# A change to a kernel

A Trainium2 kernel in raw Bass for eight cores. Each change is traced through the code before it is run; then its result is given, and at the end why.

## The inputs

From the reference program:

~~~python
kernel_name = 'mk_prb_d1_jaxref_4096_41db02'
def setup_inputs(seed: int = 0):
    np.random.seed(seed)
    _w = jnp.asarray
    def _L0_attn_setup():
        import math
        import jax, jax.numpy as jnp
        import numpy as np
        IN_F, OUT_F, HID = (4096, 4096, 4096)
        WINDOW, STRIPES = (6, 3)
        def make_sparse_mask(n_in=IN_F, n_out=OUT_F, window=WINDOW, stripes=STRIPES):
            m = np.zeros((n_in, n_out), dtype=np.float32)
            stride = int(math.sqrt(n_in))
            for k in range(stripes):
                ps = stride * k
                for i in range(0, n_in, window):
                    m[ps + i:ps + i + window, i:i + window] = 1.0
            mb = m.astype(bool)
            return jnp.asarray((mb | mb.T).astype(np.float32))
        key = jax.random.key(seed)
        k1, k2, k3, k4 = jax.random.split(key, 4)
        scale = 1.0 / math.sqrt(IN_F)
        x = jax.random.normal(k1, (8, 768, IN_F), dtype=jnp.float32)
        w1 = jax.random.normal(k2, (HID, IN_F), dtype=jnp.float32) * scale
        w2 = jax.random.normal(k3, (OUT_F, HID), dtype=jnp.float32) * scale
        b2 = jax.random.normal(k4, (OUT_F,), dtype=jnp.float32) * scale
        return {'x': x, 'w1': w1, 'w2': w2, 'b2': b2, 'sparse_mask': make_sparse_mask()}
    _L0_attn_in = _L0_attn_setup()
    def _L0_ffn_setup():
        import jax, jax.numpy as jnp
        import numpy as np
        HIDDEN = 4096
        SPARSITY_RATIO = 0.1
        BLOCK_SIZE = max(1, int(HIDDEN * SPARSITY_RATIO * 2))
        def _block_diag_mask(h: int, block_size: int) -> jnp.ndarray:
            idx = jnp.arange(h) // block_size
            return idx[:, None] == idx[None, :]
        key = jax.random.key(seed)
        kx, kw = jax.random.split(key)
        x = jax.random.normal(kx, (8, 2048, HIDDEN), dtype=jnp.float32)
        mask = _block_diag_mask(HIDDEN, BLOCK_SIZE)
        eye = jnp.eye(HIDDEN, dtype=jnp.float32)
        W = eye + 0.1 * jax.random.normal(kw, (HIDDEN, HIDDEN), dtype=jnp.float32)
        W = W * mask.astype(jnp.float32) + eye * (~mask).astype(jnp.float32)
        return {'x': x, 'W': W, 'mask': mask}
    _L0_ffn_in = _L0_ffn_setup()
    _d = {
        "L0_attn_x": _L0_attn_in["x"],
        "L0_attn_w1": _L0_attn_in["w1"],
        "L0_attn_w2": _L0_attn_in["w2"],
        "L0_attn_b2": _L0_attn_in["b2"],
        "L0_attn_sparse_mask": _L0_attn_in["sparse_mask"],
        "L0_ffn_W": _L0_ffn_in["W"],
        "L0_ffn_mask": _L0_ffn_in["mask"],
    }
    _x0 = _d["L0_attn_x"]
    _d["L0_attn_x"] = jax.random.normal(jax.random.fold_in(jax.random.key(seed), 1), (2, 4096, 4096), dtype=_x0.dtype)
    del _x0
    return _d
~~~

## The kernel

This version passes the check below.

~~~python
import numpy as np
import concourse.bass as bass
import concourse.mybir as mybir
from concourse.bass_utils import run_bass_kernel_spmd
from contextlib import ExitStack
F32 = mybir.dt.float32
BF16 = mybir.dt.bfloat16
U8 = mybir.dt.uint8
AF = mybir.ActivationFunctionType
ALU = mybir.AluOpType
AX = mybir.AxisListType
NT = 8192
D = 4096
TS = 512
SC = 32
RC = 64
EPS = 1e-5
NB = 8
EARLY = 6
XS = 8
NQ = 8
NGR = RC // 4
UB = 7
NEGM, EX2E, MSQ, VAR, SD, RSTD, NMR, TOT = 0, 4, 8, 12, 16, 20, 24, 28
def build_program():
    nc = bass.Bass("TRN2", target_bir_lowering=False)
    x_in = nc.dram_tensor("x_in", [RC, 128, D], F32, kind="ExternalInput").ap()
    xres_in = nc.dram_tensor("xres_in", [NT, TS], F32, kind="ExternalInput").ap()
    w1_in = nc.dram_tensor("w1_in", [NB, 128, SC * 512], F32, kind="ExternalInput").ap()
    w2_in = nc.dram_tensor("w2_in", [128, SC * TS], F32, kind="ExternalInput").ap()
    b2_in = nc.dram_tensor("b2_in", [128, TS], F32, kind="ExternalInput").ap()
    sm_in = nc.dram_tensor("sm_in", [D, TS], F32, kind="ExternalInput").ap()
    W_in = nc.dram_tensor("W_in", [128, SC * TS], F32, kind="ExternalInput").ap()
    fm_in = nc.dram_tensor("fm_in", [128, SC * TS], U8, kind="ExternalInput").ap()
    perm_in = nc.dram_tensor("perm_in", [128, 128], F32, kind="ExternalInput").ap()
    diag_in = nc.dram_tensor("diag_in", [128, 96], F32, kind="ExternalInput").ap()
    out_t = nc.dram_tensor("out_t", [NT, TS], F32, kind="ExternalOutput").ap()
    with ExitStack() as es:
        E = es.enter_context
        Ab = E(nc.sbuf_tensor("Ab", [128, SC * TS], BF16))
        WmT = E(nc.sbuf_tensor("WmT", [128, SC * TS], BF16))
        w2T = E(nc.sbuf_tensor("w2T", [128, SC * TS], BF16))
        w1r = E(nc.sbuf_tensor("w1r", [128, 8 * 2048], BF16))
        xi = E(nc.sbuf_tensor("xi", [128, 2 * D], BF16))
        aux = E(nc.sbuf_tensor("aux", [128, 6 * TS], F32))
        acc = E(nc.sbuf_tensor("acc", [128, TS], F32))
        csA = E(nc.sbuf_tensor("csA", [128, TS], F32))
        csW = E(nc.sbuf_tensor("csW", [128, TS], F32))
        b2B = E(nc.sbuf_tensor("b2B", [128, TS], F32))
        ta = E(nc.sbuf_tensor("ta", [128, 2 * TS], F32))
        Tq = E(nc.sbuf_tensor("Tq", [128, 1024], F32))
        S = E(nc.sbuf_tensor("S", [128, 1024], F32))
        yb = E(nc.sbuf_tensor("yb", [128, 6 * TS], F32))
        tb = E(nc.sbuf_tensor("tb", [128, 2 * TS], F32))
        tv = E(nc.sbuf_tensor("tv", [128, 2 * TS], F32))
        perm = E(nc.sbuf_tensor("perm", [128, 128], BF16))
        diag = E(nc.sbuf_tensor("diag", [128, 96], F32))
        ones = E(nc.sbuf_tensor("ones", [128, 128], F32))
        onesb = E(nc.sbuf_tensor("onesb", [128, 128], BF16))
        R = E(nc.sbuf_tensor("R", [128, 32], F32))
        Rr = E(nc.sbuf_tensor("Rr", [128, 32], F32))
        R3 = E(nc.sbuf_tensor("R3", [128, 96], BF16))
        Pd = E(nc.sbuf_tensor("Pd", [128, 96], F32))
        stt = E(nc.sbuf_tensor("stt", [128, 3 * 36], F32))
        ps = [E(nc.psum_tensor(f"ps{i}", [128, 512], F32)) for i in range(8)]
        allsems = []
        def sem(name):
            s = E(nc.semaphore("sm_" + name))
            allsems.append(s)
            return s
        c_ld = [sem(f"c_ld{i}") for i in range(3)]
        w2_ld = [sem(f"w2_ld{i}") for i in range(8)]
        w1_ld = [sem(f"w1_ld{i}") for i in range(8)]
        sm_ld = [sem(f"sm_ld{i}") for i in range(6)]
        x_ld = [sem(f"x_ld{i}") for i in range(XS)]
        W_ld = [sem(f"W_ld{i}") for i in range(3)]
        fm_ld = [sem(f"fm_ld{i}") for i in range(3)]
        xr_ld = [sem(f"xr_ld{i}") for i in range(6)]
        stored = [sem(f"stored{i}") for i in range(6)]
        w1_used = sem("w1_used")
        a_mm = sem("a_mm")
        unit_mm = sem("unit_mm")
        sumw_mm = sem("sumw_mm")
        small_mm = sem("small_mm")
        a_ev = sem("a_ev")
        acc_op = sem("acc_op")
        ones_set = sem("ones_set")
        x_sum = sem("x_sum")
        xsq_read = sem("xsq_read")
        chain = sem("chain")
        r3_set = sem("r3_set")
        var_set = sem("var_set")
        st_set = sem("st_set")
        y_ev = sem("y_ev")
        f_ev = sem("f_ev")
        small_ev = sem("small_ev")
        x_sq = sem("x_sq")
        y_raw = sem("y_raw")
        sumw_ev = sem("sumw_ev")
        sd_set = sem("sd_set")
        prep_a = sem("prep_a")
        prep_b = sem("prep_b")
        prep_v = sem("prep_v")
        gelu_done = sem("gelu_done")
        w_mask = sem("w_mask")
        u_a = sem("u_a")
        u_op = sem("u_op")
        pre_v = sem("pre_v")
        pre_g = sem("pre_g")
        nums = [s.num for s in allsems]
        assert max(nums) - min(nums) + 1 == len(nums), "sems not contiguous"
        nc.gpsimd.sem_clear(range(min(nums), max(nums) + 1))
        nc.all_engine_barrier()
        w2T32 = w2T.ap().rearrange("p (c t) -> p c t", t=TS)
        Ab32 = Ab.ap().rearrange("p (c t) -> p c t", t=TS)
        WmT32 = WmT.ap().rearrange("p (c t) -> p c t", t=TS)
        w1s = w1r.ap().rearrange("p (s d c) -> p s d c", s=8, c=512)
        fms = aux.ap().bitcast(BF16)
        xsq = w1r.ap()[:, 8192:16384].bitcast(F32)
        def xt(j):
            s = j % XS
            if s < 2:
                return xi[:, s * D:(s + 1) * D]
            if s < 4:
                return w1r[:, (s - 2) * D:(s - 1) * D]
            return w2T[:, (s - 4) * D:(s - 3) * D]
        def xc(j, c):
            return xt(j).rearrange("p (h k l) -> p h k l", h=8, l=4)[:, c // 4, :, c % 4]
        def x_count(j):
            return 16 * (j // XS + 1)
        def auxs(k):
            return aux[:, (k % 6) * TS:(k % 6 + 1) * TS]
        def ybs(i):
            return yb[:, (i % 6) * TS:(i % 6 + 1) * TS]
        def two(buf, i):
            return buf[:, (i % 2) * TS:(i % 2 + 1) * TS]
        def st(g, at, n=4):
            return stt[:, (g % 3) * 36 + at:(g % 3) * 36 + at + n]
        def sti(i, at):
            return st(i // 4, at + i % 4, 1)
        pieces = [(b, q) for q in range(8) for b in (0, 1)] + [
            (b, q) for b in range(2, NB) for q in range(8)]
        piece_no = {p: n for n, p in enumerate(pieces)}
        used_at = {n: n + 1 for n in range(64)}
        used_at[14], used_at[13] = 14, 15
        def y_unit(i):
            return i if i < EARLY else 2 * i
        def f_unit(i):
            return EARLY + i if i < EARLY else 2 * i + 1
        def unit_bank(u):
            return ps[u % UB]
        def group_at(i, c):
            for g in range(2, NGR):
                if (i, c) == ((9, 16) if g == 2 else (13, 8) if g == 3 else (4 * g, 24)):
                    return g
            return None
        def group_small(g):
            return 1 + g
        def tensor_program(t):
            def bank_free(u):
                v = u - UB
                if v < 0:
                    t.wait_ge(a_ev, 28 + max(0, u - 3))
                elif v < EARLY:
                    t.wait_ge(y_raw, v + 1)
                elif v < 2 * EARLY:
                    t.wait_ge(f_ev, v - EARLY + 1)
                elif v % 2 == 0:
                    t.wait_ge(y_ev, v // 2 - EARLY + 1)
                else:
                    t.wait_ge(f_ev, v // 2 + 1)
            def y_product(i):
                bank_free(y_unit(i))
                if i == EARLY:
                    t.wait_ge(sumw_ev, 1)
                t.wait_ge(x_ld[i % XS], x_count(i))
                for c in range(SC):
                    if i == 0 and c >= 28:
                        t.wait_ge(a_ev, c + 1)
                    m = t.matmul(unit_bank(y_unit(i))[:, :], xc(i, c),
                                 Ab32[:, c, :], start=(c == 0), stop=(c == SC - 1))
                m.then_inc(unit_mm, 1)
            def f_product(i):
                bank_free(f_unit(i))
                for c in range(SC):
                    m = t.matmul(unit_bank(f_unit(i))[:, :], xc(i, c),
                                 WmT32[:, c, :], start=(c == 0), stop=(c == SC - 1))
                    if group_at(i, c) is not None:
                        group_product(group_at(i, c))
                m.then_inc(unit_mm, 1)
            def w_sum(c):
                if c == 0:
                    bank_free(2 * EARLY)
                m = t.matmul(unit_bank(2 * EARLY)[:, :], onesb[:, :], WmT32[:, c, :],
                             start=(c == 0), stop=(c == SC - 1))
                if c == SC - 1:
                    m.then_inc(sumw_mm, 1)
            def group_product(g):
                t.wait_ge(small_ev, group_small(g))
                t.wait_ge(r3_set, g + 1)
                if g == 0:
                    t.wait_ge(c_ld[2], 16)
                t.matmul(ps[7][:, 0:96], perm[:, :], R3[:, :],
                         start=True, stop=True).then_inc(small_mm, 1)
            for q in range(6):
                for dd in range(4):
                    d = 4 * q + dd
                    for b in (0, 1):
                        n = piece_no[b, q]
                        t.wait_ge(w1_ld[n % 8], 16 * (n // 8 + 1))
                        t.wait_ge(w2_ld[q], 16)
                        for j in range(4):
                            i = t.matmul(ps[b * 4 + j][:, :],
                                         w1s[:, n % 8, dd, j * 128:(j + 1) * 128],
                                         w2T32[:, d, :], start=(d == 0), stop=False)
                        if dd == 3:
                            i.then_inc(w1_used, 1)
            for b in range(NB):
                for q in range(6 if b < 2 else 0, 8):
                    n = piece_no[b, q]
                    t.wait_ge(w1_ld[n % 8], 16 * (n // 8 + 1))
                    t.wait_ge(w2_ld[q], 16)
                    for dd in range(4):
                        d = 4 * q + dd
                        for j in range(4):
                            if d == 0:
                                t.wait_ge(a_ev, 4 * (b - 2) + j + 1)
                            i = t.matmul(ps[(b % 2) * 4 + j][:, :],
                                         w1s[:, n % 8, dd, j * 128:(j + 1) * 128],
                                         w2T32[:, d, :], start=(d == 0), stop=(d == SC - 1))
                            if d == SC - 1:
                                i.then_inc(a_mm, 1)
                            elif dd == 3 and j == 3:
                                i.then_inc(w1_used, 1)
            y_product(0)
            y_product(1)
            t.wait_ge(acc_op, SC)
            t.wait_ge(ones_set, 2)
            t.matmul(ps[7][:, :], ones[:, :], acc[:, :],
                     start=True, stop=True).then_inc(small_mm, 1)
            for i in range(2, EARLY):
                y_product(i)
            group_product(0)
            for c in range(SC):
                if c % 4 == 0:
                    t.wait_ge(w_mask, c // 4 + 1)
                w_sum(c)
                for i in range(EARLY):
                    if c == 0:
                        bank_free(f_unit(i))
                    m = t.matmul(unit_bank(f_unit(i))[:, :], xc(i, c),
                                 WmT32[:, c, :], start=(c == 0), stop=(c == SC - 1))
                    if c == SC - 1:
                        m.then_inc(unit_mm, 1)
                if c == 24:
                    group_product(1)
            for i in range(EARLY, RC):
                y_product(i)
                f_product(i)
        def vector_program(v):
            ops = [0]
            def a_evacuate(k):
                v.wait_ge(a_mm, k + 1)
                v.wait_ge(sm_ld[k % 6], 16 * (k // 6 + 1))
                v.tensor_tensor(Ab32[:, k, :], ps[(k // 4 % 2) * 4 + k % 4][:, :], auxs(k),
                                ALU.mult).then_inc(a_ev, 1)
            def a_accumulate(k):
                v.wait_ge(a_ev, k + 1)
                if k == 0:
                    v.tensor_copy(acc[:, :], Ab32[:, 0, :]).then_inc(acc_op, 1)
                else:
                    v.wait_ge(acc_op, k)
                    v.tensor_tensor(acc[:, :], acc[:, :], Ab32[:, k, :],
                                    ALU.add).then_inc(acc_op, 1)
            def sums(src, dst, read):
                v.tensor_reduce(dst, src.rearrange("p (h k l) -> p k h l", h=8, l=4),
                                AX.XY, ALU.add).then_inc(read, 1)
            def squares_sum(j):
                v.wait_ge(x_sq, j + 1)
                sums(xsq, S[:, 512 + (j % 4) * 128:512 + (j % 4 + 1) * 128], xsq_read)
            def x_sums(j):
                v.wait_ge(x_ld[j % XS], x_count(j))
                sums(xt(j), S[:, (j % 4) * 128:(j % 4 + 1) * 128], x_sum)
            def statistics(j):
                squares_sum(j)
                x_sums(j)
            def step(i):
                ops[0] += 1
                i.then_inc(chain, 1)
            def after():
                v.wait_ge(chain, ops[0])
            def group_first(g):
                v.wait_ge(xsq_read, 4 * g + 4)
                v.wait_ge(x_sum, 4 * g + 4)
                step(v.transpose(Tq[:, :], S[:, :]))
                after()
                step(v.tensor_reduce(R[:, :], Tq.ap().rearrange("p (b k) -> p b k", k=32),
                                     AX.X, ALU.add))
                after()
                R8 = R.ap().rearrange("p (b j) -> p b j", j=4)
                Rr8 = Rr.ap().rearrange("p (b j) -> p b j", j=4)
                R38 = R3.ap().rearrange("p (b x j) -> p b x j", x=3, j=4)
                if g >= 1:
                    v.wait_ge(small_mm, group_small(g - 1) + 1)
                step(v.tensor_copy(R38[:, :, 0, :], R8))
                after()
                step(v.tensor_tensor(Rr8, R8, R38[:, :, 0, :], ALU.subtract))
                after()
                step(v.tensor_copy(R38[:, :, 1, :], Rr8))
                after()
                v.tensor_tensor(R38[:, :, 2, :], Rr8, R38[:, :, 1, :],
                                ALU.subtract).then_inc(r3_set, 1)
            def group_second(g):
                if g == 0:
                    v.wait_ge(c_ld[1], 16)
                v.wait_ge(small_mm, group_small(g) + 1)
                v.tensor_tensor(Pd[:, :], ps[7][:, 0:96], diag[:, :],
                                ALU.mult).then_inc(small_ev, 1)
                v.wait_ge(small_ev, group_small(g) + 1)
                if g >= 3:
                    v.wait_ge(prep_v, 4 * (g - 2))
                    v.wait_ge(prep_b, 4 * (g - 2))
                    v.wait_ge(gelu_done, 4 * (g - 2))
                step(v.tensor_reduce(st(g, TOT, 8), Pd.ap().rearrange("p (b k) -> p b k", k=12),
                                     AX.X, ALU.add))
                after()
                step(v.tensor_scalar(st(g, NEGM), st(g, TOT), -1.0 / D, None, ALU.mult))
                step(v.tensor_scalar(st(g, EX2E), st(g, TOT + 4), 1.0 / D, EPS,
                                     ALU.mult, ALU.add))
                after()
                step(v.tensor_tensor(st(g, MSQ), st(g, NEGM), st(g, NEGM), ALU.mult))
                after()
                v.tensor_tensor(st(g, VAR), st(g, EX2E), st(g, MSQ),
                                ALU.subtract).then_inc(var_set, 1)
                v.wait_ge(sd_set, g + 1)
                step(v.reciprocal(st(g, RSTD), st(g, SD)))
                after()
                v.tensor_tensor(st(g, NMR), st(g, NEGM), st(g, RSTD),
                                ALU.mult).then_inc(st_set, 1)
            def y_evacuate(i):
                v.wait_ge(unit_mm, y_unit(i) + 1)
                v.wait_ge(u_op, i + 1)
                v.tensor_tensor(ybs(i), unit_bank(y_unit(i))[:, :], ybs(i),
                                ALU.add).then_inc(y_ev, 1)
            def f_evacuate(i):
                v.wait_ge(unit_mm, f_unit(i) + 1)
                v.wait_ge(st_set, i // 4 + 1)
                if i < EARLY:
                    v.wait_ge(xr_ld[i % 6], 16)
                else:
                    v.wait_ge(pre_g, i + 1)
                v.scalar_tensor_tensor(auxs(i), unit_bank(f_unit(i))[:, :], sti(i, RSTD),
                                       auxs(i), ALU.mult, ALU.add).then_inc(f_ev, 1)
            v.memset(ones[:, :], 1.0).then_inc(ones_set, 1)
            v.memset(onesb[:, :], 1.0).then_inc(ones_set, 1)
            for b in range(NB):
                for j in range(4):
                    a_evacuate(4 * b + j)
                for j in range(4):
                    a_accumulate(4 * b + j)
            for j in range(4):
                statistics(j)
            group_first(0)
            statistics(4)
            statistics(5)
            group_second(0)
            statistics(6)
            statistics(7)
            group_first(1)
            group_second(1)
            for i in range(EARLY):
                f_evacuate(i)
            y_evacuate(6)
            statistics(8)
            f_evacuate(6)
            y_evacuate(7)
            statistics(9)
            f_evacuate(7)
            statistics(10)
            statistics(11)
            group_first(2)
            for i in range(8, RC):
                j = i + 4
                if i % 4 == 0:
                    if j < RC:
                        squares_sum(j)
                    group_second(i // 4)
                    if j < RC:
                        x_sums(j)
                    y_evacuate(i)
                else:
                    y_evacuate(i)
                    if i % 4 == 1:
                        f_evacuate(i - 1)
                    if j < RC:
                        statistics(j)
                        if j % 4 == 3:
                            group_first(j // 4)
                    f_evacuate(i)
        def scalar_program(s):
            def square(j):
                s.wait_ge(x_ld[j % XS], x_count(j))
                if j == 0:
                    s.wait_ge(a_mm, 32)
                else:
                    s.wait_ge(xsq_read, j)
                s.activation(xsq, xt(j), AF.Square).then_inc(x_sq, 1)
            def raw(i):
                s.wait_ge(unit_mm, i + 1)
                s.activation(ybs(i), unit_bank(i)[:, :], AF.Identity).then_inc(y_raw, 1)
            def root(g):
                s.wait_ge(var_set, g + 1)
                s.activation(st(g, SD), st(g, VAR), AF.Sqrt).then_inc(sd_set, 1)
            def prepare(i):
                s.wait_ge(st_set, i // 4 + 1)
                if i == 0:
                    s.wait_ge(c_ld[0], 16)
                if i < EARLY:
                    if i >= 2:
                        s.wait_ge(u_a, i - 1)
                    s.activation(two(ta, i), csA[:, :], AF.Identity,
                                 scale=sti(i, NEGM)).then_inc(prep_a, 1)
                else:
                    s.wait_ge(pre_g, i - 5)
                    s.activation(ybs(i), csA[:, :], AF.Identity, scale=sti(i, NEGM))
                if i >= 2:
                    s.wait_ge(u_op, i - 1)
                s.activation(two(tb, i), b2B[:, :], AF.Identity,
                             scale=sti(i, SD)).then_inc(prep_b, 1)
                if i >= EARLY:
                    prepare_w(i)
            def prepare_w(i):
                if i == 0:
                    s.wait_ge(sumw_ev, 1)
                if i >= 2:
                    s.wait_ge(pre_v, i - 1)
                s.activation(two(tv, i), csW[:, :], AF.Identity,
                             scale=sti(i, NMR)).then_inc(prep_v, 1)
            def gelu(i):
                if i < EARLY:
                    s.wait_ge(u_op, i + 1)
                else:
                    s.wait_ge(y_ev, i - EARLY + 1)
                s.activation(ybs(i), ybs(i), AF.Gelu, scale=sti(i, RSTD)).then_inc(gelu_done, 1)
            def column_sums_a():
                s.wait_ge(small_mm, 1)
                s.activation(csA[:, :], ps[7][:, :], AF.Identity).then_inc(small_ev, 1)
            def column_sums_w():
                s.wait_ge(sumw_mm, 1)
                s.activation(csW[:, :], unit_bank(2 * EARLY)[:, :],
                             AF.Identity).then_inc(sumw_ev, 1)
            square(0)
            raw(0)
            square(1)
            raw(1)
            column_sums_a()
            square(2)
            raw(2)
            square(3)
            raw(3)
            square(4)
            raw(4)
            square(5)
            raw(5)
            square(6)
            root(0)
            prepare(0)
            prepare(1)
            square(7)
            root(1)
            column_sums_w()
            prepare_w(0)
            prepare_w(1)
            gelu(0)
            gelu(1)
            prepare(2)
            prepare(3)
            prepare_w(2)
            prepare_w(3)
            gelu(2)
            gelu(3)
            prepare(4)
            prepare(5)
            square(8)
            prepare_w(4)
            prepare_w(5)
            gelu(4)
            gelu(5)
            prepare(6)
            gelu(6)
            square(9)
            prepare(7)
            gelu(7)
            square(10)
            square(11)
            square(12)
            for i in range(8, RC):
                if i % 4 == 0:
                    root(i // 4)
                    prepare(i)
                    if i + 5 < RC:
                        square(i + 5)
                    gelu(i)
                    prepare(i + 1)
                else:
                    gelu(i)
                    if i % 4 < 3:
                        prepare(i + 1)
                    if i + 5 < RC:
                        square(i + 5)
        def gpsimd_program(g_):
            def w1_load(n):
                b, q = pieces[n]
                if n >= 8:
                    released(n - 8)
                g_.dma_start(out=w1r[:, (n % 8) * 2048:(n % 8 + 1) * 2048],
                             in_=w1_in[b, :, q * 2048:(q + 1) * 2048]
                             ).then_inc(w1_ld[n % 8], 16)
            def released(n):
                b, q = pieces[n]
                if q == 7:
                    g_.wait_ge(a_mm, 4 * (b + 1))
                else:
                    whole = [m for m in range(64) if pieces[m][1] != 7]
                    order = sorted(whole, key=lambda m: used_at[m])
                    g_.wait_ge(w1_used, order.index(n) + 1)
            def x_load(j):
                if j >= XS:
                    g_.wait_ge(unit_mm, f_unit(j - XS) + 1)
                    g_.wait_ge(x_sum, j - XS + 1)
                    g_.wait_ge(x_sq, j - XS + 1)
                elif j >= 4:
                    g_.wait_ge(a_mm, 32)
                elif j >= 2:
                    released(52 + 2 * j)
                    released(53 + 2 * j)
                g_.dma_start(out=xt(j), in_=x_in[j, :, :]).then_inc(x_ld[j % XS], 16)
            def w_load(q):
                if q < 3:
                    g_.wait_ge(a_ev, 32)
                else:
                    g_.wait_ge(w_mask, q - 2)
                g_.dma_start(out=fms[:, (q % 3) * 2048:(q % 3 + 1) * 2048],
                             in_=fm_in[:, q * 2048:(q + 1) * 2048]
                             ).then_inc(fm_ld[q % 3], 16)
                g_.dma_start(out=WmT[:, q * 2048:(q + 1) * 2048],
                             in_=W_in[:, q * 2048:(q + 1) * 2048]
                             ).then_inc(W_ld[q % 3], 16)
            def mask(q):
                g_.wait_ge(W_ld[q % 3], 16 * (q // 3 + 1))
                g_.wait_ge(fm_ld[q % 3], 16 * (q // 3 + 1))
                w = WmT[:, q * 2048:(q + 1) * 2048]
                g_.tensor_tensor(w, w, fms[:, (q % 3) * 2048:(q % 3 + 1) * 2048],
                                 ALU.mult).then_inc(w_mask, 1)
            def bias(i):
                if i < EARLY:
                    g_.wait_ge(y_raw, i + 1)
                    g_.wait_ge(prep_a, i + 1)
                    g_.tensor_tensor(ybs(i), ybs(i), two(ta, i), ALU.add).then_inc(u_a, 1)
                    g_.wait_ge(u_a, i + 1)
                g_.wait_ge(prep_b, i + 1)
                g_.tensor_tensor(ybs(i), ybs(i), two(tb, i), ALU.add).then_inc(u_op, 1)
            def add_w(i):
                if i < EARLY:
                    g_.wait_ge(f_ev, i + 1)
                else:
                    g_.wait_ge(xr_ld[i % 6], 16 * (i // 6 + 1))
                g_.wait_ge(prep_v, i + 1)
                g_.tensor_tensor(auxs(i), auxs(i), two(tv, i), ALU.add).then_inc(pre_v, 1)
            def add_gelu(i):
                g_.wait_ge(gelu_done, i + 1)
                g_.wait_ge(pre_v, i + 1)
                g_.tensor_tensor(auxs(i), auxs(i), ybs(i), ALU.add).then_inc(pre_g, 1)
            for q in range(8):
                g_.dma_start(out=w2T[:, q * 2048:(q + 1) * 2048],
                             in_=w2_in[:, q * 2048:(q + 1) * 2048]).then_inc(w2_ld[q], 16)
                w1_load(2 * q)
                w1_load(2 * q + 1)
            for n in range(16, 64):
                w1_load(n)
            x_load(0)
            g_.dma_start(out=perm[:, :], in_=perm_in[:, :]).then_inc(c_ld[2], 16)
            for j in range(1, XS):
                x_load(j)
            w_load(0)
            w_load(1)
            w_load(2)
            for q in range(NQ):
                mask(q)
                if q + 3 < NQ:
                    w_load(q + 3)
            for i in range(4):
                bias(i)
            for j in range(8, 8 + EARLY):
                x_load(j)
            for i in range(4):
                add_w(i)
                add_gelu(i)
            bias(4)
            bias(5)
            for i in (4, 5):
                add_w(i)
                add_gelu(i)
            for i in (6, 7):
                bias(i)
                add_w(i)
                add_gelu(i)
                x_load(i + 8)
            for i in range(8, RC):
                if i % 4 == 0:
                    bias(i)
                    add_w(i)
                add_gelu(i)
                if i % 4 < 3:
                    bias(i + 1)
                    add_w(i + 1)
                if i + 8 < RC:
                    x_load(i + 8)
        def sync_program(sy):
            def mask_load(k):
                if k >= 6:
                    sy.wait_ge(a_ev, k - 5)
                sy.dma_start(out=auxs(k), in_=sm_in[k * 128:(k + 1) * 128, :]
                             ).then_inc(sm_ld[k % 6], 16)
            def residual_load(i):
                if i < 6:
                    sy.wait_ge(w_mask, (7, 7, 8, 8, 6, 6)[i])
                else:
                    sy.wait_ge(stored[i % 6], 16 * (i // 6))
                sy.dma_start(out=auxs(i), in_=xres_in[i * 128:(i + 1) * 128, :]
                             ).then_inc(xr_ld[i % 6], 16)
            def store(i):
                if i < EARLY:
                    sy.wait_ge(pre_g, i + 1)
                else:
                    sy.wait_ge(f_ev, i + 1)
                sy.dma_start(out=out_t[i * 128:(i + 1) * 128, :], in_=auxs(i)
                             ).then_inc(stored[i % 6], 16)
            sy.wait_ge(w1_used, 6)
            for k in range(SC):
                mask_load(k)
            sy.dma_start(out=b2B[:, :], in_=b2_in[:, :]).then_inc(c_ld[0], 16)
            sy.dma_start(out=diag[:, :], in_=diag_in[:, :]).then_inc(c_ld[1], 16)
            for i in range(6):
                residual_load(i)
            for i in range(RC):
                store(i)
                if i + 6 < RC:
                    residual_load(i + 6)
            for i in range(6):
                sy.wait_ge(stored[i], 16 * ((RC - 1 - i) // 6 + 1))
        with nc.Block() as block:
            block.tensor(tensor_program)
            block.vector(vector_program)
            block.scalar(scalar_program)
            block.gpsimd(gpsimd_program)
            block.sync(sync_program)
    return nc
def kernel(L0_attn_x, L0_attn_w1, L0_attn_w2, L0_attn_b2, L0_attn_sparse_mask,
           L0_ffn_W, L0_ffn_mask):
    x = np.ascontiguousarray(np.asarray(L0_attn_x, dtype=np.float32)).reshape(NT, D)
    w1 = np.asarray(L0_attn_w1, dtype=np.float32)
    w2 = np.asarray(L0_attn_w2, dtype=np.float32)
    b2 = np.asarray(L0_attn_b2, dtype=np.float32)
    sm = np.asarray(L0_attn_sparse_mask, dtype=np.float32)
    Wf = np.asarray(L0_ffn_W, dtype=np.float32)
    fm = np.asarray(L0_ffn_mask).astype(np.uint8)
    xT = np.ascontiguousarray(x.reshape(RC, 128, 8, 4, 128).transpose(0, 4, 2, 1, 3)
                              ).reshape(RC, 128, D)
    w1T = np.ascontiguousarray(w1.reshape(SC, 128, NB, 512).transpose(2, 1, 0, 3)
                               ).reshape(NB, 128, SC * 512)
    def chunked(rows):
        return np.ascontiguousarray(rows.reshape(TS, SC, 128).transpose(2, 1, 0)
                                    ).reshape(128, SC * TS)
    p = np.arange(128)
    perm = (p[:, None] % 32 == p[None, :] % 32).astype(np.float32)
    diag = (p[:, None] // 32 == np.arange(96)[None, :] % 4).astype(np.float32)
    nc = build_program()
    in_maps = []
    for c in range(8):
        cs = c * TS
        in_maps.append({
            "x_in": xT,
            "xres_in": np.ascontiguousarray(x[:, cs:cs + TS]),
            "w1_in": w1T,
            "w2_in": chunked(w2[cs:cs + TS, :]),
            "b2_in": np.ascontiguousarray(np.broadcast_to(b2[cs:cs + TS], (128, TS))),
            "sm_in": np.ascontiguousarray(sm[:, cs:cs + TS]),
            "W_in": chunked(Wf[cs:cs + TS, :]),
            "fm_in": chunked(fm[cs:cs + TS, :]),
            "perm_in": perm,
            "diag_in": diag,
        })
    res = run_bass_kernel_spmd(nc, in_maps, core_ids=list(range(8)))
    out = np.concatenate([np.asarray(r["out_t"], dtype=np.float32)
                          for r in res.results], axis=1)
    return out.reshape(2, 4096, 4096)
~~~

## The check

Each version is built for the chip and then run in the instruction-level simulator with its race detector on. The run must end, and the outputs must be finite and agree with the reference within bounds. A version can fail by a data race, a semaphore race, a deadlock, NaN or inf, wrong values, a read of memory that it has not written, or a refusal by the build. The simulator fills memory that was never written with NaN and refuses most reads of bytes that still belong to an earlier tile.

## Change 1, to the kernel above

~~~diff
--- before.py
+++ after.py
@@ -56,7 +56,6 @@
         perm = E(nc.sbuf_tensor("perm", [128, 128], BF16))
         diag = E(nc.sbuf_tensor("diag", [128, 96], F32))
         ones = E(nc.sbuf_tensor("ones", [128, 128], F32))
-        onesb = E(nc.sbuf_tensor("onesb", [128, 128], BF16))
         R = E(nc.sbuf_tensor("R", [128, 32], F32))
         Rr = E(nc.sbuf_tensor("Rr", [128, 32], F32))
         R3 = E(nc.sbuf_tensor("R3", [128, 96], BF16))
@@ -80,10 +79,10 @@
         w1_used = sem("w1_used")
         a_mm = sem("a_mm")
         unit_mm = sem("unit_mm")
-        sumw_mm = sem("sumw_mm")
         small_mm = sem("small_mm")
         a_ev = sem("a_ev")
         acc_op = sem("acc_op")
+        accw_op = sem("accw_op")
         ones_set = sem("ones_set")
         x_sum = sem("x_sum")
         xsq_read = sem("xsq_read")
@@ -96,7 +95,6 @@
         small_ev = sem("small_ev")
         x_sq = sem("x_sq")
         y_raw = sem("y_raw")
-        sumw_ev = sem("sumw_ev")
         sd_set = sem("sd_set")
         prep_a = sem("prep_a")
         prep_b = sem("prep_b")
@@ -155,7 +153,7 @@
                     return g
             return None
         def group_small(g):
-            return 1 + g
+            return 1 + g if g < 2 else 2 + g
         def tensor_program(t):
             def bank_free(u):
                 v = u - UB
@@ -171,8 +169,6 @@
                     t.wait_ge(f_ev, v // 2 + 1)
             def y_product(i):
                 bank_free(y_unit(i))
-                if i == EARLY:
-                    t.wait_ge(sumw_ev, 1)
                 t.wait_ge(x_ld[i % XS], x_count(i))
                 for c in range(SC):
                     if i == 0 and c >= 28:
@@ -188,13 +184,6 @@
                     if group_at(i, c) is not None:
                         group_product(group_at(i, c))
                 m.then_inc(unit_mm, 1)
-            def w_sum(c):
-                if c == 0:
-                    bank_free(2 * EARLY)
-                m = t.matmul(unit_bank(2 * EARLY)[:, :], onesb[:, :], WmT32[:, c, :],
-                             start=(c == 0), stop=(c == SC - 1))
-                if c == SC - 1:
-                    m.then_inc(sumw_mm, 1)
             def group_product(g):
                 t.wait_ge(small_ev, group_small(g))
                 t.wait_ge(r3_set, g + 1)
@@ -235,7 +224,7 @@
             y_product(0)
             y_product(1)
             t.wait_ge(acc_op, SC)
-            t.wait_ge(ones_set, 2)
+            t.wait_ge(ones_set, 1)
             t.matmul(ps[7][:, :], ones[:, :], acc[:, :],
                      start=True, stop=True).then_inc(small_mm, 1)
             for i in range(2, EARLY):
@@ -244,7 +233,6 @@
             for c in range(SC):
                 if c % 4 == 0:
                     t.wait_ge(w_mask, c // 4 + 1)
-                w_sum(c)
                 for i in range(EARLY):
                     if c == 0:
                         bank_free(f_unit(i))
@@ -256,6 +244,11 @@
                     group_product(1)
             for i in range(EARLY, RC):
                 y_product(i)
+                if i == 7:
+                    t.wait_ge(accw_op, SC)
+                    t.wait_ge(small_ev, 3)
+                    t.matmul(ps[7][:, :], ones[:, :], acc[:, :],
+                             start=True, stop=True).then_inc(small_mm, 1)
                 f_product(i)
         def vector_program(v):
             ops = [0]
@@ -272,6 +265,15 @@
                     v.wait_ge(acc_op, k)
                     v.tensor_tensor(acc[:, :], acc[:, :], Ab32[:, k, :],
                                     ALU.add).then_inc(acc_op, 1)
+            def w_accumulate(c):
+                v.wait_ge(w_mask, c // 4 + 1)
+                if c == 0:
+                    v.wait_ge(small_mm, 1)
+                    v.tensor_copy(acc[:, :], WmT32[:, 0, :]).then_inc(accw_op, 1)
+                else:
+                    v.wait_ge(accw_op, c)
+                    v.tensor_tensor(acc[:, :], acc[:, :], WmT32[:, c, :],
+                                    ALU.add).then_inc(accw_op, 1)
             def sums(src, dst, read):
                 v.tensor_reduce(dst, src.rearrange("p (h k l) -> p k h l", h=8, l=4),
                                 AX.XY, ALU.add).then_inc(read, 1)
@@ -352,7 +354,6 @@
                 v.scalar_tensor_tensor(auxs(i), unit_bank(f_unit(i))[:, :], sti(i, RSTD),
                                        auxs(i), ALU.mult, ALU.add).then_inc(f_ev, 1)
             v.memset(ones[:, :], 1.0).then_inc(ones_set, 1)
-            v.memset(onesb[:, :], 1.0).then_inc(ones_set, 1)
             for b in range(NB):
                 for j in range(4):
                     a_evacuate(4 * b + j)
@@ -367,10 +368,14 @@
             statistics(6)
             statistics(7)
             group_first(1)
+            for c in range(12):
+                w_accumulate(c)
             group_second(1)
             for i in range(EARLY):
                 f_evacuate(i)
             y_evacuate(6)
+            for c in range(12, SC):
+                w_accumulate(c)
             statistics(8)
             f_evacuate(6)
             y_evacuate(7)
@@ -412,6 +417,10 @@
                 s.wait_ge(var_set, g + 1)
                 s.activation(st(g, SD), st(g, VAR), AF.Sqrt).then_inc(sd_set, 1)
             def prepare(i):
+                prepare_y(i)
+                if i >= EARLY:
+                    prepare_w(i)
+            def prepare_y(i):
                 s.wait_ge(st_set, i // 4 + 1)
                 if i == 0:
                     s.wait_ge(c_ld[0], 16)
@@ -427,11 +436,9 @@
                     s.wait_ge(u_op, i - 1)
                 s.activation(two(tb, i), b2B[:, :], AF.Identity,
                              scale=sti(i, SD)).then_inc(prep_b, 1)
-                if i >= EARLY:
-                    prepare_w(i)
             def prepare_w(i):
                 if i == 0:
-                    s.wait_ge(sumw_ev, 1)
+                    s.wait_ge(small_ev, 4)
                 if i >= 2:
                     s.wait_ge(pre_v, i - 1)
                 s.activation(two(tv, i), csW[:, :], AF.Identity,
@@ -446,9 +453,8 @@
                 s.wait_ge(small_mm, 1)
                 s.activation(csA[:, :], ps[7][:, :], AF.Identity).then_inc(small_ev, 1)
             def column_sums_w():
-                s.wait_ge(sumw_mm, 1)
-                s.activation(csW[:, :], unit_bank(2 * EARLY)[:, :],
-                             AF.Identity).then_inc(sumw_ev, 1)
+                s.wait_ge(small_mm, 4)
+                s.activation(csW[:, :], ps[7][:, :], AF.Identity).then_inc(small_ev, 1)
             square(0)
             raw(0)
             square(1)
@@ -468,29 +474,24 @@
             prepare(1)
             square(7)
             root(1)
-            column_sums_w()
-            prepare_w(0)
-            prepare_w(1)
             gelu(0)
             gelu(1)
-            prepare(2)
-            prepare(3)
-            prepare_w(2)
-            prepare_w(3)
-            gelu(2)
-            gelu(3)
-            prepare(4)
-            prepare(5)
+            for i in (2, 4):
+                prepare(i)
+                prepare(i + 1)
+                gelu(i)
+                gelu(i + 1)
+            prepare_y(6)
+            gelu(6)
             square(8)
-            prepare_w(4)
-            prepare_w(5)
-            gelu(4)
-            gelu(5)
-            prepare(6)
-            gelu(6)
+            prepare_y(7)
+            gelu(7)
+            column_sums_w()
+            for i in range(4):
+                prepare_w(i)
             square(9)
-            prepare(7)
-            gelu(7)
+            for i in range(4, 8):
+                prepare_w(i)
             square(10)
             square(11)
             square(12)
@@ -589,23 +590,17 @@
                 mask(q)
                 if q + 3 < NQ:
                     w_load(q + 3)
-            for i in range(4):
+            for i in range(EARLY):
                 bias(i)
             for j in range(8, 8 + EARLY):
                 x_load(j)
-            for i in range(4):
+            bias(6)
+            bias(7)
+            for i in range(8):
                 add_w(i)
                 add_gelu(i)
-            bias(4)
-            bias(5)
-            for i in (4, 5):
-                add_w(i)
-                add_gelu(i)
-            for i in (6, 7):
-                bias(i)
-                add_w(i)
-                add_gelu(i)
-                x_load(i + 8)
+            x_load(14)
+            x_load(15)
             for i in range(8, RC):
                 if i % 4 == 0:
                     bias(i)
~~~

### Trace

1. The diff, hunk by hunk.
 - `onesb` (SBUF, 256 bytes a partition) is removed.
 - `sumw_mm` and `sumw_ev` are removed and `accw_op` is added, all from `allsems`.
 - `group_small(g)` becomes 1+g for g<2 and 2+g after, which shifts the `small_mm`/`small_ev` indices.
 - `y_product` loses the `sumw_ev` wait at i=6.
 - `w_sum` goes, and with it 32 matmuls into `unit_bank(12)` = `ps[5]`.
 - `ones_set` is waited at 1 and its second memset goes.
 - The tensor queue gains, at i=7, a matmul of `ones` by `acc` into `ps[7]`.
 - `w_accumulate` is new on the vector queue: it reuses `acc`, 12 calls before `group_second(1)` and 20 after `y_evacuate(6)`.
 - `prepare` is split into `prepare_y` and `prepare_w`; `prepare_w(0)` waits `small_ev` 4; `column_sums_w` reads `ps[7]` after `small_mm` 4.
 - The scalar queue is reordered: `prepare_y(6)`, `gelu(6)`, `square(8)`, `prepare_y(7)`, `gelu(7)`, `column_sums_w`, then `prepare_w(0)`..`prepare_w(7)`.
 - The gpsimd queue is reordered: `bias(0..5)`, `x_load(8..13)`, `bias(6)`, `bias(7)`, then `add_w`/`add_gelu` for 0..7, then `x_load(14)`, `x_load(15)`.

2. Semaphore names and space. No remaining printed line uses `onesb`, `sumw_mm` or `sumw_ev`. `accw_op` is made through `sem`, so it joins the contiguous range that is cleared. SBUF shrinks.

3. The `small_mm` and `small_ev` counts. In tensor order the `small_mm` increments are: column sums of A (1), group 0 (2), group 1 (3), the new matmul (4), group 2 at f_product(9) (5). `group_small(2)` is 4, so `group_product(2)` waits `small_ev` 4, which is the copy into `csW`. `group_second(2)` waits `small_mm` 5, and its own increment makes `small_ev` 5. `group_first(2)` waits `group_small(1) + 1` = 3, which is the last reader of `R3`; `group_first(3)` waits 5. Two engines increment `small_ev`, but each increment follows a matmul that waited for the preceding value, so the order 1 scalar, 2 and 3 vector, 4 scalar, 5 vector is fixed.

4. Bank `ps[7]` and `acc`. Could the new matmul overwrite group 1's product before it is read? `t.wait_ge(small_ev, 3)` follows the vector read of group 1. Could `w_accumulate(0)` overwrite `acc` while the first matmul reads it? `v.wait_ge(small_mm, 1)` holds it until that matmul has completed, and that matmul itself waited `acc_op` 32. Later steps wait `accw_op` c before reading `acc`. Engine and operand types are legal: a copy or add of bf16 SBUF into fp32 SBUF on the vector engine.

5. Bank `ps[5]` after `w_sum` leaves. `y_product(6)` is unit 12; `bank_free(12)` gives v=5 and waits `y_raw` 6, the read of unit 5. The removed `sumw_ev` wait protected only the w_sum result in this bank, which no longer exists.

6. Vector before `group_second(1)`. `w_accumulate(0..11)` needs `w_mask` 3. The masks run on gpsimd before any `bias`; they depend on `a_ev`, loads and `w_mask` itself. `group_product(1)` needs `r3_set` 2, from `group_first(1)`, which precedes the 12 additions. `root(1)` on scalar comes after `square(7)`, which needs `xsq_read` 7 from `statistics(6)`. This stretch runs through.

7. Scalar through gelu(5). `gelu(0)` needs `u_op` 1 from `bias(0)`, whose `prep_a` and `prep_b` come from `prepare(0)`. Then i=2: `prepare(2)` waits `u_a` 1 and `u_op` 1, both reached. `bias(2)`, `bias(3)` follow, then `gelu(2)`, `gelu(3)`. i=4: `prepare(4)` waits `st_set` 2, met by `group_second(1)`, and `u_a` 3. `gelu(4)`, `gelu(5)` close with `u_op` 6. Every one of these `prepare` calls has i<6, so `if i >= EARLY: prepare_w(i)` is not taken: `prep_v` is still 0.

8. Next on scalar is `prepare_y(6)`. The body between the hunks is unaltered: for i >= EARLY it executes `s.wait_ge(pre_g, i - 5)`, so here `pre_g` >= 1, before `s.activation(ybs(i), csA[:, :], ...)`. That wait protects slot 6 % 6 = 0 of `yb`, where `gelu(0)`'s result waits for `add_gelu(0)`. Who can raise `pre_g` to 1 by then?

9. `pre_g` is incremented only in `add_gelu`. `add_gelu(0)` waits `pre_v` 1. `pre_v` is incremented only in `add_w`; `add_w(0)` waits `f_ev` 1 and `g_.wait_ge(prep_v, 1)`. `prep_v` is incremented only at the end of `prepare_w`. The first `prepare_w` on the scalar queue is `prepare_w(0)`, issued after `column_sums_w()`, behind `prepare_y(6)` on the same queue. The Trainium skill's PSUM page states that the ScalarE queue is strict FIFO, so the later instruction cannot pass the blocked one. This is a cycle: `prepare_y(6)` -> `pre_g` 1 -> `add_w(0)` -> `prep_v` 1 -> `prepare_w(0)` -> after `prepare_y(6)`.

10. A second cycle through gpsimd. `bias(6)` precedes `add_w(0)` there and waits `prep_b` 7. `prepare(0..5)` give 6; the seventh comes from `prepare_y(6)`, which waits `pre_g` 1, behind `bias(6)` itself. So even a `prep_v` that had arrived would not release it.

11. Was the former order free of this? Formerly `prepare_w(0)` and its companions came before `prepare(6)`, and gpsimd ran `add_w(0)`/`add_gelu(0)` before `bias(6)`, so `pre_g` reached 1 first. The reorder moved both sides behind the wait and left the wait in place.

12. The other queues at the stall. Vector finishes `f_evacuate(0..5)` (residual loads only wait `w_mask`) and then blocks in `y_evacuate(6)` on `u_op` 7. So `w_accumulate(12..31)` never issue. Tensor completes y_product(7), as `bank_free(14)` needs only `f_ev` 2, and blocks on `accw_op` 32. Sync blocks in `store(0)` on `pre_g` 1. All five queues are blocked or behind blocked ones.

13. Anything met earlier? Gpsimd `x_load(8)` waits `unit_mm` 7, `x_sum` 1 and `x_sq` 1, which covers the readers of that slot: products, sums and square. `x_load(9..13)` do likewise, up to `unit_mm` 12. `csW` is not read before the stall. The `ones_set` 1 wait covers the remaining memset. No race or unwritten read shows up before the stall.

14. Weighing. The cycle in step 9 holds on every schedule, since each semaphore on it has a single producer and the queues are in order. No other fault found precedes it. The forecast is that the run never ends: scalar waits in `prepare_y(6)` for `pre_g` 1, which depends on `prepare_w(0)` behind it.

Verdict before the run: it deadlocks (chance of passing: 2 in 100).

### Result

The version deadlocked.

~~~text
DeadlockException: Deadlock detected!
simulate(): machine quiescent with 5 timeline(s) still parked — deadlock:
  Core 0: PL waits for ACT, ACT waits for PL.
  Core 0: PL is stuck at I-8209 (EventSemaphore, just before kernel.py:563): sm_prep_b (Sem172) is 6 and must be >= 7. ACT I-7227 (Activation, kernel.py:437) would add 1, but comes 3 instructions after I-7224, where ACT is stuck; 57 more instructions would add to it.
  Core 0: ACT is stuck at I-7224 (EventSemaphore, just before kernel.py:434): sm_pre_g (Sem179) is 0 and must be >= 1. PL I-8218 (TensorTensor, kernel.py:574) would add 1, but comes 9 instructions after I-8209, where PL is stuck; 63 more instructions would add to it.
  Core 0: SP is stuck at I-8984 (EventSemaphore, just before kernel.py:632): sm_pre_g (Sem179) is 0 and must be >= 1. PL I-8218 (TensorTensor, kernel.py:574) would add 1, but comes 9 instructions after I-8209, where PL is stuck; 63 more instructions would add to it.
  Core 0: PE is stuck at I-1831 (EventSemaphore, just before kernel.py:250): sm_accw_op (Sem157) is 12 and must be >= 32. DVE I-6010 (TensorTensor, kernel.py:275) would add 1, but comes 4 instructions after I-6006, where DVE is stuck; 19 more instructions would add to it.
  Core 0: DVE is stuck at I-6006 (EventSemaphore, just before kernel.py:345): sm_u_op (Sem177) is 6 and must be >= 7. PL I-8210 (TensorTensor, kernel.py:563) would add 1, but comes 1 instruction after I-8209, where PL is stuck; 57 more instructions would add to it.
~~~

## Trying a fix

Steps 9 and 10: ACT I-7224 needs sm_pre_g 1, PL I-8209 sm_prep_b 7. DVE's accw_op 12, needing 32, and prepare_w(6) behind gelu(7) close further cycles. The repair puts all sums, csW and additions 0–5 before tile 6, and prepare_w(6) before gelu(7).

~~~diff
--- before.py
+++ after.py
@@ -374,7 +374,7 @@
             for i in range(EARLY):
                 f_evacuate(i)
-            y_evacuate(6)
             for c in range(12, SC):
                 w_accumulate(c)
+            y_evacuate(6)
             statistics(8)
             f_evacuate(6)
@@ -482,15 +482,13 @@
                 gelu(i)
                 gelu(i + 1)
-            prepare_y(6)
+            column_sums_w()
+            for i in range(EARLY):
+                prepare_w(i)
+            prepare(6)
             gelu(6)
             square(8)
-            prepare_y(7)
+            prepare(7)
             gelu(7)
-            column_sums_w()
-            for i in range(4):
-                prepare_w(i)
             square(9)
-            for i in range(4, 8):
-                prepare_w(i)
             square(10)
             square(11)
@@ -595,7 +593,10 @@
             for j in range(8, 8 + EARLY):
                 x_load(j)
+            for i in range(EARLY):
+                add_w(i)
+                add_gelu(i)
             bias(6)
             bias(7)
-            for i in range(8):
+            for i in (6, 7):
                 add_w(i)
                 add_gelu(i)
~~~

The sum matmul needs only f_ev 2 and accw_op 32, both now before y_evacuate(6). Then csW releases additions 0 to 5 and pre_g 1 before prepare(6). Tile 7 gets f_evacuate(6) because prepare(6) precedes gelu(7). The small_mm and small_ev counts stay 4 for this sum and 5 for group 2. The main risk is a hazard that the stall hid in the reused acc or ps[7], but their waits cover every reader found. Chance of passing: 92 in 100.

The patched version passed the check.

The pass confirms that the run ends without a reported race; a chip was not tried. The patch cures the deadlock and keeps the new sum. It gives up preparing and evacuating tile 6 before `csW`. It also orders more than needed: of `pre_g`, `prepare_y(6)` needs only 1, yet it now stands behind six `prepare_w` calls, and `bias(6)` behind six additions. No hunk was tested alone. The forecast's "needs only" is false: `t.wait_ge(small_ev, 3)` also guards that matmul. PE waits for `accw_op` 32, and DVE raises it.

## Why change 1 failed

On gpsimd, `bias(6)` waits for `prep_b` 7, which `prepare_y(6)` would raise. On scalar, `prepare_y(6)` first waits for `pre_g` 1, which `add_gelu(0)` would raise, behind `bias(6)`. A queue cannot pass its own unmet wait, and every remaining producer of `prep_b` and `pre_g` stands later on the same two queues. Before the change, `add_gelu(0)` stood before `bias(6)`, and `prepare_w(0)` before `prepare(6)`. The Trainium skill's PSUM page calls these queues strict FIFO, so a chip would hang too (not run).

The trace in hindsight. The trace's forecast was right. Steps 8 to 10 decided it. Step 14 ranks the `prep_v` loop of step 9 as the cause, while the message names the `prep_b` loop of step 10. Both are real in the code, but gpsimd parks in `bias(6)` before it reaches `add_w(0)`. The patched version has neither loop. The result confirms step 12 queue by queue. It reports no race before the stall, in line with step 13. The trace stopped at the stall and did not follow the later loop through `gelu(7)`, which the try found by reading and removed. No step rests on a left-out line.

To carry over. When calls are reordered on several in-order queues, list, for each wait whose place relative to its producers changed, the increments that it still needs and what now stands before each of them on its own queue. A wait that was satisfied by the former order, like `pre_g` here, can close a cycle though its line did not change.
